# A change to a kernel

A Trainium2 kernel in raw Bass. Each change is traced through the code before it is run; then its result is given, and at the end why.

## The kernel

This version passes the check below. Parts that the changes do not touch are left out, as marked.

~~~python
import numpy as np
import concourse.bass as bass
import concourse.mybir as mybir
from concourse.alu_op_type import AluOpType as ALU
from contextlib import ExitStack
F32 = mybir.dt.float32
R32 = mybir.dt.float32r
I32 = mybir.dt.int32
U32 = mybir.dt.uint32
BF16 = mybir.dt.bfloat16
ACT = mybir.ActivationFunctionType
AX = mybir.AxisListType
P = 128
B, L, D = 64, 64, 256
TOK = B * L
H, DH = 16, 16
# ... lines 17 to 23 stand in the diff
NG = TOK // GTOK
NCTX = 64
NE, TOPK, HID = 16, 4, 176
REST, HALF = HID - P, P // 2
HEAD = HID - HALF
CLIP = 54
DROP = NCTX - CLIP + 1
SLOTS = TOK + P
# ... lines 32 to 34 left out
N_OUT = TOK + P + N_PAD
N_TILES = TOK * TOPK // P + NE - 1
# ... lines 37 to 39 left out
FLY = 3
PIECES = 12
def open_flows(eng, flows):
    for flow in flows:
        if flow.lead:
            eng.sem_inc(flow.sem, flow.lead * flow.per)
class Flow:
    def __init__(self, sem, per=1, lead=1):
        self.sem, self.per, self.lead = sem, per, lead
    def sig(self, ins):
        ins.then_inc(self.sem, 1)
    def wait(self, eng, n, j=None):
        v = (n + self.lead) * self.per + (self.per if j is None else j)
        if not (isinstance(v, int) and v <= self.lead * self.per):
            eng.wait_ge(self.sem, v)
def attention_phase(nc, t, prefetch, prefetch_rows):
    ctx = ExitStack()
# ... lines 57 to 64 stand in the diff
            return sems[-1]
        ctx.callback(nc.all_engine_barrier)
        ctx.callback(nc.clear_and_free_semaphores, sems)
        flows = []
# ... lines 69 to 272 stand in the diff
                nonlocal c
# ... lines 274 to 421 stand in the diff
        self.grown, self.picked = sb("grown", [NE, NG, NE]), sb("picked", [NE, 2, NG, NE])
        self.count, self.begun_i = sb("count", [NE, 2, NG]), sb("begun_i", [NE, 2, NG], I32)
        self.begun, self.total = sb("begun", [NE, 2, NG]), sb("total", [NE, 2])
        self.opens, self.end = sb("opens", [NE, 1]), sb("tiles_end", [NE, 1])
        self.past, self.weight = sb("past", [NE, N_TILES]), sb("tile_weight", [NE, 2])
        self.inside, self.reach = sb("inside", [NE, N_TILES], BF16), sb("reach", [NE, NG, N_TILES], BF16)
        self.limit, self.step = sb("limit", [NE, NG]), sb("step", [NE, NG + 1], BF16)
        self.e, self.start = sb("tile_e", [1, N_TILES]), sb("tile_start", [1, N_TILES])
        self.s_in, self.s_v, self.s_p = sem("tt_in"), sem("tt_v"), sem("tt_p")
    TILES, PAST, REACH = 9, 11, 26
    def load(self, eng, t):
        eng.dma_start(self.number[:, :], t["number"]).then_inc(self.s_in, 16)
    def on_vector(self, nc, eng, hist, ident, bank, side, table, before, pad_at, s_pad_at):
        v = nc.vector
        k = [0]
        def link(ins):
            k[0] += 1
            ins.then_inc(self.s_v, 1)
            eng.wait_ge(self.s_v, k[0])
# ... lines 441 to 477 left out
    def on_tensor(self, nc, eng, tri, ones, bank, side):
        eng.wait_ge(self.s_v, self.TILES)
        nc.tensor.matmul(bank[0:NE, 0:1], tri[0:NE, 0:NE], self.total[:, 0:1], start=True, stop=True).then_inc(self.s_p, 1)
# ... lines 481 to 487 left out
        for g in range(NG):
            last = nc.tensor.matmul(sums, self.step[:, g + 1:g + 2], self.reach[:, g, :], start=False, stop=g == NG - 1)
        last.then_inc(self.s_p, 1)
class CrossInputs:
    LOADS = 19
    ZEROS = 3
    def __init__(self, sb, sem, place):
# ... lines 495 to 500 left out
        self.tri, self.ident = sb("tri", [P, P]), sb("identb", [P, P])
# ... lines 502 to 504 left out
        self.x1 = place[:, 0:NX1 * G].rearrange("p (g t d) -> p g t d", g=NX1, t=GT)
        self.ct = place[:, 5 * G:7 * G].rearrange("p (g c n) -> p g c n", g=2, c=DC)
        self.s_w, self.s_pad = sem("sb_w"), sem("sb_pad")
        self.s_ct = [sem(f"sb_ct{k}") for k in range(2)]
        self.s_x1 = [sem(f"sb_x1{k}") for k in range(NX1)]
    def load_x1(self, eng, t, n):
        eng.dma_start(self.x1[:, n % NX1, :, :], t["x1g"][n, :, :, :].rearrange("t p d -> p t d")).then_inc(self.s_x1[n % NX1], 16)
    def load(self, eng, t):
        pairs = [(tile[:, :, :], t[n][:, 0:tile.shape[2]].rearrange("(c p) o -> p c o", p=P)) for tile, n in (
# ... lines 514 to 527 left out
        eng.dma_start(t["out"][TOK:TOK + P, :], t["pads"][0:P, 0:D]).then_inc(self.s_pad, 16)
        eng.dma_start(t["out"][TOK + P:N_OUT, :], t["pads"][P:P + N_PAD, 0:D]).then_inc(self.s_pad, 16)
def cross_phase(nc, t, keep):
    ctx = ExitStack()
    with ctx:
        def sb(name, shape, dt=F32):
            return ctx.enter_context(nc.sbuf_tensor(name, shape, dt))
        sems = []
        def sem(name):
            sems.append(nc.alloc_semaphore(name))
            return sems[-1]
        ctx.callback(nc.all_engine_barrier)
        ctx.callback(nc.clear_and_free_semaphores, sems)
        flows = []
        def flow(name, per=1, lead=1):
            flows.append(Flow(sem(name), per, lead))
            return flows[-1]
        R = [ctx.enter_context(nc.psum_tensor(f"bank{k}", [P, 512], F32)) for k in range(8)]
        pre = keep["pre"]
        wq, wo, wrest, w1s, w3s, w2s, w2rest, gb, scal, tri, ident, ct = (
# ... lines 548 to 554 left out
        place = keep["w13_hi"][:, :, :, :].bitcast(F32).rearrange("p c e h -> p (c e h)")
        late = keep["w2"][:, 0, :, :, :].bitcast(F32).rearrange("p c e d -> p (c e d)")
        G = GT * D
        x1 = pre.x1
# ... lines 559 to 565 left out
        mv = sb("mvb", [P, 2, GT, 2])
        ve = sb("ve", [P, 2, GT])
        rstd = sb("rstd", [P, 2, GT])
        nm = sb("nmb", [P, 2, GT])
        mx = sb("mxb", [P, GT])
# ... lines 571 to 575 left out
        pr = sb("prb", [P, GT, NCTX])
        prt = sb("prt", [P, GT, P])
        den = sb("denb", [P, GT])
        rden = sb("rdenb", [P, GT])
# ... lines 580 to 593 left out
        s_settled, s_coef, s_init = (sem(n) for n in ("sb_settled", "sb_coef", "sb_init"))
        s_cb, s_pads = sem("sb_cb"), sem("sb_pads")
        s_x1 = pre.s_x1
        f_out = [flow(f"fb_out{k}", 32) for k in range(NX2)]
        s_sc = [sem(f"fb_sc{k}") for k in range(FLY)]
# ... lines 599 to 603 left out
        def settle(eng):
            eng.sem_inc(s_settled, 1)
# ... lines 606 to 611 left out
        def norm(tag, src, xh, in_ready, out_free):
            i = 0 if tag == "A" else 1
            fst, frs, fxh = f["st" + tag], f["rs"], f["xh" + tag]
            lag = 2 * i
            def stats(eng, n):
# ... lines 617 to 628 left out
            def apply(eng, n):
                frs.wait(eng, n + lag)
                out_free(eng, n)
                for k in range(GT):
                    last = nc.scalar.activation(xh(n)[:, k, :], src(n)[:, k, :], ACT.Identity,
# ... lines 634 to 660 left out
            def link(ins):
                f["rs"].sig(ins)
                c[0] += 1
                f["rs"].wait(eng, m, c[0])
# ... lines 665 to 671 left out
            f["rs"].sig(v.scalar_tensor_tensor(nm[:, k, :], mv[:, k, :, 0], -1.0, y, ALU.mult, ALU.mult))
# ... lines 673 to 729 left out
        def expo(eng, n):
            f["neg"].wait(eng, n)
            f["pm"].wait(eng, n - 1)
            f["ex"].sig(nc.scalar.activation(ex[:, :, :], neg[:, :, :], ACT.Exp, scale=-1.0))
# ... lines 734 to 800 left out
        LG, RK, TOT = 0, GT * NE, 2 * GT * NE
        RESTS = slice(0, REST)
        GATED, GATES = slice(P // 2, P // 2 + REST), slice(P - NE, P)
# ... lines 804 to 828 left out
            def link(ins, wait=True):
                f["rt"].sig(ins)
                c[0] += 1
                if wait:
                    f["rt"].wait(eng, n, c[0])
# ... lines 834 to 990 left out
        order = dict(
            t=[(1, sc_mm), (2, t_c), (3, sh_mm), (1, p_t), (0, t_a), (1, y_mm), (2, rest_mm), (0, at_mm(1)), (2, l_t),
               (0, at_mm(0)), (0, bp_mm), (2, rk_mm), (3, ys_mm(0)), (3, ys_mm(1)), (2, table_mm)],
            v=[(1, negs), (1, tops), (1, masks), (-1, stA), (3, split_lo(range(0, 4))), (1, x2_), (1, stC),
               (-1, root, NG + 2), (2, choose), (3, hs_), (3, split_lo(range(4, 7))), (2, shares), (2, spread), (2, hsr_),
               (3, xf_(0)), (3, xf_(1)), (2, table), (3, split_lo(range(7, NE)))],
# ... lines 997 to 999 left out
        def run(eng, who):
            for i in range(-1, NG + LAST):
                for stage, what, *count in order[who]:
                    if 0 <= i - stage < (count[0] if count else NG):
                        what(eng, i - stage)
        block = ctx.enter_context(nc.Block())
# ... lines 1006 to 1029 left out
        def _(eng):
            nc.gpsimd.memset(rows[:, :, :, ID:ROW], 0.0).then_inc(s_init, 1)
            nc.gpsimd.memset(prt[:, :, :], 0.0).then_inc(s_init, 1)
            nc.gpsimd.memset(hsr[:, :, :], 0.0).then_inc(s_init, 1)
            eng.wait_ge(s_init, 3)
            eng.wait_ge(s_pad, 16 * pre.ZEROS)
            run(eng, "g")
        @block.scalar
        def _(eng):
            eng.wait_ge(s_w, 16 * pre.LOADS)
            nc.scalar.activation(cf[:, 0:1], scal[:, 2:3], ACT.Exp, scale=-1.0).then_inc(s_coef, 1)
            nc.scalar.activation(cf[:, 1:2], scal[:, 3:4], ACT.Exp).then_inc(s_coef, 1)
            eng.wait_ge(s_init, 3)
            run(eng, "s")
# ... lines 1044 to 1049 left out
            def link(ins):
                k[0] += 1
                ins.then_inc(s_coef, 1)
                eng.wait_ge(s_coef, k[0])
# ... lines 1054 to 1068 left out
        def _(eng):
            eng.wait_ge(s_w, 16 * pre.LOADS)
            eng.wait_ge(s_cb, 3)
            run(eng, "t")
def expert_phase(nc, t, keep):
    ctx = ExitStack()
    with ctx:
        def sb(name, shape, dt=F32):
            return ctx.enter_context(nc.sbuf_tensor(name, shape, dt))
        def sem(name):
            return ctx.enter_context(nc.semaphore(name))
        U, YB, AHEAD, BULK = 16, 8, 13, 8
        table, w13, w2 = keep["table"], keep["w13"], keep["w2"]
        R = [ctx.enter_context(nc.psum_tensor(f"cbank{k}", [P, 512], F32)) for k in range(8)]
        ident = keep["pre"].ident
        before = keep["before"]
        xg = sb("xg", [P, U, ROW])
        w13_hi, w13_lo = keep["w13_hi"], w13.bitcast(R32)
        xt_hi, xt_lo = sb("xtc_hi", [P, 2, DC, P], R32), sb("xtc_lo", [P, 2, DC, P], R32)
# ... lines 1088 to 1093 left out
        s_settled, s_done = sem("sc_settled"), sem("sc_done")
        s_e = [sem(f"sc_e{k}") for k in range(U)]
        f_o = [Flow(sem(f"sc_o{k}"), 16, 0) for k in range(U)]
        f = {n: Flow(sem("fc_" + n)) for n in ("t", "t_hi", "t_ev", "h", "h2", "hh", "sg", "st", "st_hi", "st_ev", "y", "y_ev")}
        s_hi, s_lo = sem("sc_hi"), sem("sc_lo")
        def settle(eng):
            eng.sem_inc(s_settled, 1)
        def split_hi(eng, n, p):
            if n < NE:
                nc.scalar.activation(w2_hi[:, :, n, :], w2_lo[:, :, n, :].bitcast(F32), ACT.Copy).then_inc(s_hi, 1)
        def split_lo(eng, n, p):
            if n < NE:
                eng.wait_ge(s_hi, n + 1)
                nc.vector.tensor_tensor(w2_lo[:, :, n, :], w2_lo[:, :, n, :].bitcast(F32), w2_hi[:, :, n, :].bitcast(F32),
                                        ALU.subtract).then_inc(s_lo, 1)
        def landed(eng, n):
            f_o[n % U].wait(eng, n // U)
            eng.sem_inc(s_done, 1)
        def load(eng, n, p):
            start = eng.value_load(table[0:1, n, 0:1], min_val=0, max_val=N_ROWS - P)
            if n >= AHEAD:
                landed(eng, n - AHEAD)
            eng.dma_start(xg[:, p, :], t["xs"][bass.ds(start, P), :]).then_inc(s_e[p], 16)
        def t_mm(eng, n, p):
            eng.wait_ge(s_e[p], 16 * (n // U + 1))
            f["t_ev"].wait(eng, n - 2)
            for ch in range(DC):
                last = nc.tensor.transpose(R[p % 2][:, ch * P:(ch + 1) * P], xg[:, p, ch * P:(ch + 1) * P], ident[:, :])
# ... lines 1122 to 1126 left out
        def accumulate(out, pairs):
            for j, (stationary, moving) in enumerate(pairs):
                last = nc.tensor.matmul(out, stationary, moving, start=j == 0, stop=j == len(pairs) - 1)
            return last
# ... lines 1131 to 1205 left out
        def scatter(eng, n, p):
# ... lines 1207 to 1212 left out
            nc.gpsimd.indirect_dma_start(t["out"], bass.IndirectOffsetOnAxis(ap=xg[:, p, ID:ID + 1].bitcast(U32), axis=0),
                                         yw[:, p % YB, :], None, compute_op=ALU.add).then_inc(f_o[p].sem, 16)
        DEPTH = 8
# ... lines 1216 to 1221 left out
        def run(eng, who):
            mine = sorted((o for o in plan if o[1] == who), key=lambda o: o[0])
            for i in range(N_TILES + DEPTH):
                for _, _, stage, what in mine:
                    n = i - stage
                    if 0 <= n < N_TILES:
                        what(eng, n, n % U)
        block = ctx.enter_context(nc.Block())
        @block.sync
        def _(eng):
            open_flows(eng, list(f.values()) + f_o)
            eng.sem_inc(s_done, 1)
            run(eng, "y")
            for n in range(N_TILES - AHEAD, N_TILES):
                landed(eng, n)
        @block.gpsimd
        def _(eng):
            run(eng, "g")
        @block.scalar
        def _(eng):
            run(eng, "s")
        @block.vector
        def _(eng):
            run(eng, "v")
        @block.tensor
        def _(eng):
            run(eng, "t")
def decoder_layer(nc, t):
    with ExitStack() as ctx:
        def sb(name, shape, dt=F32):
            return ctx.enter_context(nc.sbuf_tensor(name, shape, dt))
        def sem(name):
            return ctx.enter_context(nc.semaphore(name))
        t = dict(t)
        for name, shape in (("x1", (TOK, D)), ("xs", (N_ROWS, ROW))):
            t[name] = nc.dram_tensor(name + "_scratch", shape, F32, kind="Internal").ap()
        for name in ("x1", "out"):
            t[name + "g"] = t[name][0:TOK, :].rearrange("(g t p) d -> g t p d", t=GT, p=P)
        w13_hi = sb("w13_hi", [P, DC, NE, 2 * HID], R32)
        pre = CrossInputs(sb, sem, w13_hi[:, :, :, :].bitcast(F32).rearrange("p c e h -> p (c e h)"))
        keep = dict(w13_hi=w13_hi, pre=pre, base=pre.base, table=sb("table", [1, N_TILES, 3], I32),
                    before=sb("before", [1, N_TILES], I32), pad_at=sb("pad_at", [1, NE], I32),
                    **{n: sem(n + "_exp") for n in ("s_w", "s_pad_at", "s_hi", "s_lo")})
        attention_phase(nc, dict(t, x1=t["x1"].rearrange("(g p a) d -> g p a d", p=P, a=WIN)), lambda eng: pre.load(eng, t),
                        lambda eng: [pre.load_x1(eng, t, n) for n in range(NX1)])
        keep.update(w13=sb("w13", [P, DC, NE, 2 * HID]), w2=sb("w2", [P, 2, 2, NE, D], R32))
        cross_phase(nc, t, keep)
        expert_phase(nc, t, keep)
def arrange(i):
    def flip(a):
        return np.ascontiguousarray(a.T)
    f32 = np.float32
# ... lines 1274 to 1280 stand in the diff
    w2r = i["L0_ffn_w2_routed"].transpose(1, 0, 2)
    one = {n: i["L0_xattn_" + n].reshape(1, 1) for n in ("beta_q", "beta_k", "gate", "log_tau")}
    return dict(
        x=np.ascontiguousarray(i["x"].reshape(GRP, P // WIN, WIN, STRIDE, D).transpose(0, 1, 3, 2, 4)).reshape(GRP, P, WIN, D),
        wq=flip(i["L0_attn_wq"]), wk=flip(i["L0_attn_wk"]), wv=flip(i["L0_attn_wv"]), wo=flip(i["L0_attn_wo"]),
        g=flip(i["L0_attn_g"].reshape(DC, P)),
        ident=np.eye(P, dtype=f32), ones=np.ones((P, P), f32), tri=np.triu(np.ones((P, P), f32), 1),
        bias=np.ascontiguousarray(np.broadcast_to(bias[None, :, None], (P, WIN, H))),
        ctx_t=np.ascontiguousarray(i["ctx_2048"].reshape(NG, GTOK, DC, P).transpose(0, 3, 2, 1)),
        xwq=np.ascontiguousarray(i["L0_xattn_W_qkv"][:D]), xwo=flip(i["L0_xattn_W_o"]), wrest=wrest,
        gb=i["L0_ffn_gate_b"], w1s=i["L0_ffn_w1_shared"], w3s=i["L0_ffn_w3_shared"], w2s=i["L0_ffn_w2_shared"],
        w13r=np.ascontiguousarray(np.concatenate([i["L0_ffn_w1_routed"], i["L0_ffn_w3_routed"]], axis=2)
                                  .reshape(NE, DC, P, 2 * HID).transpose(1, 2, 0, 3)),
        w2r=np.stack([w2r[0:P], np.concatenate([w2r[HEAD:HID], w2r[HEAD:HID]])]),
        ids=np.ascontiguousarray((token.T[:, None, :] + GTOK * np.arange(NG)[None, :, None]).astype(np.int32)), pads=pads,
        bases=np.ascontiguousarray(np.broadcast_to((SLOTS * np.arange(NE)).astype(f32), (P, NE))),
# ... lines 1297 to 1310 left out
~~~

## The check

Each version is built for the chip and then run in the instruction-level simulator with its race detector on. The run must end, and the outputs must be finite and agree with the reference within bounds. A version can fail by a data race, a semaphore race, a deadlock, NaN or inf, wrong values, a read of memory that it has not written, or a refusal by the build. The simulator fills memory that was never written with NaN and refuses most reads of bytes that still belong to an earlier tile.

## Change 1, to the kernel above

~~~diff
--- before.py
+++ after.py
@@ -17,7 +17,8 @@
 STRIDE = WIN = 8
 DC = D // P
 GRP = TOK // (P * WIN)
-SHARE = 0.55
+PAIRS = TOK // (2 * P)
+QUAD, XR, KR, PVR = 4, 12, 11, 3
 LN_EPS, RMS_EPS = 1e-5, 1e-6
 GT = 4
 GTOK = GT * P
@@ -57,8 +58,6 @@
     with ctx:
         def sb(name, shape, dt=F32):
             return ctx.enter_context(nc.sbuf_tensor(name, shape, dt))
-        def pb(name, shape):
-            return ctx.enter_context(nc.psum_tensor(name, shape, F32))
         sems = []
         def sem(name):
             sems.append(nc.alloc_semaphore(name))
@@ -69,204 +68,304 @@
         def flow(name, per=1, lead=1):
             flows.append(Flow(sem(name), per, lead))
             return flows[-1]
-        XB = WIN
         w_raw = sb("w_raw", [P, 4, DC, D])
-        w_neg = sb("w_neg", [P, DC, D])
-        wq_f = sb("wq_f", [P, DC, D])
         wqk, wq_lo = sb("wqk", [P, DC, 2 * D], R32), sb("wq_lo", [P, DC, D], R32)
         wv_t, wo_t = sb("wv_t", [P, DC, D], R32), sb("wo_t", [P, DC, D])
         g_col = sb("g_col", [P, DC])
-        ident = sb("ident", [P, P])
-        ones = sb("ones", [P, P])
+        ident, ones = sb("ident", [P, P]), sb("ones", [P, P])
         bias_t = sb("bias_t", [P, WIN, H])
-        wsum = sb("wsum", [P, 4])
-        wscale = sb("wscale", [P, 4])
-        whalf = sb("whalf", [P, 4])
-        wnhalf = sb("wnhalf", [P, 4])
-        qk_scale = sb("qk_scale", [P, 1])
-        vo_scale = sb("vo_scale", [P, 1])
-        power = sb("power", [P, 2])
-        x_in = sb("x_in", [P, XB, D])
-        stats = sb("stats", [P, 2, 6])
-        mv = sb("mv", [P, WIN, 2])
-        rs = sb("rs", [P, WIN, 4])
-        rq = sb("rq", [P, WIN, 1])
+        wsum, wscale, whalf, wnhalf = (sb(n, [P, 4]) for n in ("wsum", "wscale", "whalf", "wnhalf"))
+        qk_scale, vo_scale = sb("qk_scale", [P, 1]), sb("vo_scale", [P, 1])
+        power = sb("power", [P, 2, 2 * QUAD])
+        x = sb("x_ring", [P, XR, 2, D])
+        stats = sb("stats", [P, 2, 2, 6])
+        mv = sb("mv", [P, 2 * PAIRS, 2])
+        ve, rs = sb("a_ve", [P, 2, 2 * PAIRS]), sb("a_rs", [P, 2, 2 * PAIRS])
+        nm, rs1, rq = (sb(n, [P, 2 * PAIRS]) for n in ("nm", "rs1", "rq"))
         xh = sb("xh", [P, 2, D])
-        u = sb("u", [P, WIN, D])
-        qk = sb("qk", [P, 2, WIN, 2, D])
-        v_sb = sb("v_sb", [P, 2, WIN, D])
-        prod = sb("prod", [P, 2, WIN, D])
-        sraw = sb("sraw", [P, 2, WIN, H])
-        nm, rs1 = sb("nm", [P, WIN, 1]), sb("rs1", [P, WIN, 1])
-        xt_hi, xt_lo = sb("xt_hi", [P, 2, DC, P], R32), sb("xt_lo", [P, 2, DC, P], R32)
+        k_sb, v_sb = sb("k_sb", [P, 2, KR, D]), sb("v_sb", [P, 2, KR, D])
+        prod = sb("prod", [P, 2, WIN, H, DH + 1])
+        xt_hi, xt_lo = (sb(n, [P, 2, 2, DC, P], R32) for n in ("xt_hi", "xt_lo"))
         xt_f, ot = sb("xt_f", [P, 2, DC, P]), sb("ot", [P, 2, DC, P])
-        sc = sb("sc", [P, WIN, H])
-        mx = sb("mx", [P, H])
-        pr = sb("pr", [P, 2, WIN, H])
-        den = sb("den", [P, H])
-        rden = sb("rden", [P, H])
-        pv = sb("pv", [P, 2, WIN, D])
-        ps_t = pb("ps_t", [P, 512])
-        ps_qk = pb("ps_qk", [P, 512])
-        ps_v = pb("ps_v", [P, 512])
-        ps_o = pb("ps_o", [P, 512])
-        ps_p = pb("ps_p", [P, 512])
-        s_const = sem("s_const")
-        s_settled = sem("s_settled")
-        s_wraw = sem("s_wraw")
-        s_init = sem("s_init")
-        s_wsum = sem("s_wsum")
-        s_wtot = sem("s_wtot")
-        s_wq = sem("s_wq")
-        s_pool0 = sem("s_pool0")
-        s_x = [sem(f"s_x{k}") for k in range(XB)]
-        f_st = [flow(f"f_st{k}", 16) for k in range(WIN)]
-        f_stat, f_rstd, f_xh = flow("f_stat", 4), flow("f_rstd"), flow("f_xh")
-        f_rq = flow("f_rq", 2)
-        f_u, f_tr, f_hi, f_lo = flow("f_u"), flow("f_tr"), flow("f_hi", 2), flow("f_lo")
-        f_pqk, f_qk, f_v, f_nm = flow("f_pqk"), flow("f_qk"), flow("f_v"), flow("f_nm", 2)
-        f_prod_g = flow("f_prod_g")
-        f_prod, f_sm, f_exp = flow("f_prod", 2), flow("f_sm", 3), flow("f_exp")
-        f_pn, f_pv, f_o = flow("f_pn", 3), flow("f_pv"), flow("f_o")
-        f_ot, f_p, f_x1 = flow("f_ot"), flow("f_p"), flow("f_x1")
+        mx = sb("mx", [P, 2, H])
+        sc, pr = sb("sc", [P, 2, 2, WIN, H]), sb("pr", [P, 2, 2, WIN, H])
+        pv = sb("pv", [P, PVR, WIN, D])
+        w_neg, wq_f = pv[:, 0, 0:DC, :], pv[:, 0, DC:2 * DC, :]
+        ps_t, ps_v, ps_p, ps_s = (ctx.enter_context(nc.psum_tensor(n, [P, 512], F32)) for n in ("ps_t", "ps_v", "ps_p", "ps_s"))
+        ps_qk = ctx.enter_context(nc.psum_tensor("ps_qk", [P, 2, 512], F32))
+        ps_q = ctx.enter_context(nc.psum_tensor("ps_q", [P, 2, 512], F32))
+        def two(bank):
+            return bank[:, :].rearrange("p (t d) -> p t d", t=2)
+        def two_t(bank):
+            return bank[:, :].rearrange("p (t c n) -> p t c n", t=2, c=DC)
+        sraw = ps_s[:, 0:2 * WIN * H].rearrange("p (t l h) -> p t l h", t=2, l=WIN)
+        den = ps_s[:, 2 * WIN * H:2 * WIN * H + 2 * H].rearrange("p (t h) -> p t h", t=2)
+        rden = ps_s[:, 2 * WIN * H + 2 * H:2 * WIN * H + 4 * H].rearrange("p (t h) -> p t h", t=2)
+        s_const, s_wraw, s_wsum, s_wtot, s_wq, s_wqk, s_bias, s_pool0, s_settled = (sem(n) for n in (
+            "s_const", "s_wraw", "s_wsum", "s_wtot", "s_wq", "s_wqk", "s_bias", "s_pool0", "s_settled"))
+        s_x = [sem(f"s_x{k}") for k in range(XR)]
+        f_st = [flow(f"f_st{k}", 16) for k in range(XR)]
+        f_bn, f_ve, f_root = flow("f_bn", 4), flow("f_ve", 2), flow("f_root", 5)
+        f_xh, f_u, f_tr, f_hi, f_lo = flow("f_xh"), flow("f_u"), flow("f_tr"), flow("f_hi", 2), flow("f_lo")
+        f_pqk, f_ev, f_prod, f_sm, f_exp = flow("f_pqk"), flow("f_ev", 3), flow("f_prod", 2), flow("f_sm", 2), flow("f_exp")
+        f_pn, f_pv, f_o, f_ot, f_p, f_x1 = flow("f_pn", 3), flow("f_pv", 2), flow("f_o", 2), flow("f_ot"), flow("f_p"), flow("f_x1")
         def settle(eng):
             eng.sem_inc(s_settled, 1)
-        N_CONST = 3
-        w_ready = 12
-        STAT, NORM, TRANS, QKV, PROD, SOFT, PV, OT, PROJ = range(9)
-        DEPTH = PROJ
-        def run(eng, step):
-            for a in range(WIN):
-                step(0, a, lambda k, a=a: a >= k)
-            with eng.Fori(1, GRP) as g:
-                for a in range(WIN):
-                    step(g, a, lambda k: True)
-            for a in range(DEPTH):
-                step(GRP, a, lambda k, a=a: a < k)
-        def at(g, a, k):
-            return 8 * g + (a - k), (a - k) % WIN, g + (a - k) // WIN
+        def place(j):
+            s, p = j // WIN, j % WIN
+            return (KR - WIN) * s + WIN - 1 - p, p + 1
+        Q_READY, K_READY, V_READY, O_READY = 4, 12, 14, 16
+        def look(eng, j):
+            e = nc.vector
+            eng.wait_ge(s_x[j % XR], 16 * (j // XR + 1))
+            f_bn.wait(eng, j - 2)
+            for a in range(2):
+                f_bn.sig(e.bn_stats(stats[:, j % 2, a, :], x[:, j % XR, a, :]))
+            f_bn.wait(eng, j, 2)
+            for a in range(2):
+                f_bn.sig(e.bn_aggr(mv[:, 2 * j + a, :], stats[:, j % 2, a, :]))
+            if j % QUAD == QUAD - 1:
+                b = j // QUAD
+                s = slice(2 * QUAD * b, 2 * QUAD * (b + 1))
+                f_bn.wait(eng, j)
+                f_ve.sig(e.tensor_scalar(ve[:, 0, s], mv[:, s, 1], LN_EPS, None, ALU.add))
+                f_ve.sig(e.tensor_scalar(ve[:, 1, s], mv[:, s, 1], 1 + RMS_EPS, RMS_EPS * LN_EPS, ALU.mult, ALU.add))
+        def look_ahead(eng, i):
+            for j in {0: (QUAD, QUAD + 1), 1: (QUAD + 2, QUAD + 3)}.get(i, (i + QUAD + 2,)):
+                if j < PAIRS:
+                    look(eng, j)
+        def root(eng, b):
+            e = nc.gpsimd
+            s = slice(2 * QUAD * b, 2 * QUAD * (b + 1))
+            f_ve.wait(eng, b)
+            settle(eng)
+            f_root.sig(e.tensor_tensor(rs[:, :, s], ve[:, :, s], power[:, :, :], ALU.pow))
+            f_root.wait(eng, b, 1)
+            f_root.sig(e.scalar_tensor_tensor(nm[:, s], mv[:, s, 0], -1.0, rs[:, 0, s], ALU.mult, ALU.mult))
+            f_root.sig(e.tensor_scalar(rs1[:, s], rs[:, 0, s], 1.0, None, ALU.add))
+            eng.wait_ge(s_wq, Q_READY)
+            f_root.sig(e.scalar_tensor_tensor(rq[:, s], ve[:, 0, s], qk_scale[:, 0:1], rs[:, 0, s], ALU.mult, ALU.mult))
+            f_root.wait(eng, b, 4)
+            f_root.sig(e.tensor_tensor(rq[:, s], rq[:, s], rs[:, 1, s], ALU.mult))
+        def root_at(eng, i):
+            if i in (2, QUAD + 2, 2 * QUAD + 2):
+                root(eng, (i + 2) // QUAD)
+        def normed(eng, j):
+            f_root.wait(eng, j // QUAD, 2)
+            f_tr.wait(eng, j - 1)
+            for a in range(2):
+                m = 2 * j + a
+                last = nc.scalar.activation(xh[:, a, :], x[:, j % XR, a, :], ACT.Identity, bias=nm[:, m:m + 1], scale=rs[:, 0, m:m + 1])
+            f_xh.sig(last)
+        def residual(eng, j):
+            f_root.wait(eng, j // QUAD, 3)
+            f_xh.wait(eng, j)
+            f_bn.wait(eng, j)
+            settle(eng)
+            for a in range(2):
+                m = 2 * j + a
+                last = nc.scalar.activation(x[:, j % XR, a, :], x[:, j % XR, a, :], ACT.Identity, bias=nm[:, m:m + 1], scale=rs1[:, m:m + 1])
+            f_u.sig(last)
+        def turn(eng, j):
+            f_xh.wait(eng, j)
+            f_ot.wait(eng, j - 6)
+            for a in range(2):
+                for ch in range(DC):
+                    last = nc.tensor.transpose(two_t(ps_t)[:, a, ch, :], xh[:, a, ch * P:(ch + 1) * P], ident[:, :])
+            f_tr.sig(last)
+        def turned(eng, j):
+            f_tr.wait(eng, j)
+            f_pqk.wait(eng, j - 2)
+            f_hi.sig(nc.scalar.activation(xt_hi[:, j % 2, :, :, :], two_t(ps_t), ACT.Copy))
+            f_lo.wait(eng, j - 1)
+            f_hi.sig(nc.scalar.activation(xt_f[:, :, :, :], two_t(ps_t), ACT.Copy))
+        def low(eng, j):
+            f_hi.wait(eng, j)
+            f_pqk.wait(eng, j - 2)
+            f_lo.sig(nc.gpsimd.tensor_tensor(xt_lo[:, j % 2, :, :, :], xt_f[:, :, :, :], xt_hi[:, j % 2, :, :, :].bitcast(F32),
+                                             ALU.subtract))
+        def qkv(eng, j):
+            e = nc.tensor
+            if j == 0:
+                eng.wait_ge(s_wq, V_READY)
+            f_hi.wait(eng, j)
+            f_lo.wait(eng, j)
+            f_ev.wait(eng, j - 1)
+            for a in range(2):
+                o, v = ps_qk[:, a, :], ps_v[:, a * D:(a + 1) * D]
+                for ch in range(DC):
+                    hi, lo = xt_hi[:, j % 2, a, ch, :], xt_lo[:, j % 2, a, ch, :]
+                    e.matmul(o, hi, wqk[:, ch, :], start=ch == 0, stop=False)
+                    e.matmul(o[:, 0:D], hi, wq_lo[:, ch, :], start=False, stop=False)
+                    e.matmul(v, hi, wv_t[:, ch, :], start=ch == 0, stop=False)
+                    e.matmul(o, lo, wqk[:, ch, :], start=False, stop=ch == DC - 1)
+                    last = e.matmul(v, lo, wv_t[:, ch, :], start=False, stop=ch == DC - 1)
+            f_pqk.sig(last)
+        def evicted(eng, j):
+            at, _ = place(j)
+            f_root.wait(eng, j // QUAD)
+            f_pqk.wait(eng, j)
+            f_prod.wait(eng, j - 2, 1)
+            for a in range(2):
+                m = 2 * j + a
+                last = nc.scalar.activation(ps_q[:, j % 2, a * D:(a + 1) * D], ps_qk[:, a, 0:D], ACT.Identity, scale=rq[:, m:m + 1])
+            f_ev.sig(last)
+            if j >= KR:
+                f_prod.wait(eng, WIN - 1, 1)
+            f_ev.sig(nc.scalar.activation(k_sb[:, :, at, :], ps_qk[:, :, D:2 * D], ACT.Copy))
+            if j >= KR:
+                f_pv.wait(eng, WIN - 1)
+            f_ev.sig(nc.scalar.activation(v_sb[:, :, at, :], two(ps_v), ACT.Copy))
+        def scores(eng, j):
+            e = nc.vector
+            at, w = place(j)
+            if j == 0:
+                eng.wait_ge(s_bias, 2)
+            f_ev.wait(eng, j, 2)
+            f_prod.wait(eng, j - 1)
+            f_prod.sig(e.tensor_tensor(
+                prod[:, :, 0:w, :, 0:DH], k_sb[:, :, at:at + w, :].rearrange("p t l (h d) -> p t l h d", h=H),
+                ps_q[:, j % 2, :].rearrange("p (t h d) -> p t h d", t=2, h=H).unsqueeze(2).to_broadcast([P, 2, w, H, DH]), ALU.mult))
+            f_prod.wait(eng, j, 1)
+            f_sm.wait(eng, j - 1)
+            f_prod.sig(e.tensor_reduce(sraw[:, :, 0:w, :], prod[:, :, 0:w, :, :], AX.X, ALU.add))
+            f_prod.wait(eng, j)
+            f_sm.sig(e.tensor_reduce(mx[:, :, :], sraw[:, :, 0:w, :].rearrange("p t l h -> p t h l"), AX.X, ALU.max))
+            f_sm.wait(eng, j, 1)
+            f_exp.wait(eng, j - 2)
+            f_sm.sig(e.tensor_tensor(sc[:, j % 2, :, 0:w, :], sraw[:, :, 0:w, :],
+                                     mx[:, :, :].unsqueeze(2).to_broadcast([P, 2, w, H]), ALU.subtract))
+        def expo(eng, j):
+            _, w = place(j)
+            f_sm.wait(eng, j)
+            f_pv.wait(eng, j - 2)
+            f_exp.sig(nc.scalar.activation(pr[:, j % 2, :, 0:w, :], sc[:, j % 2, :, 0:w, :], ACT.Exp))
+        def weigh(eng, j):
+            e = nc.vector
+            _, w = place(j)
+            p = pr[:, j % 2, :, 0:w, :]
+            f_exp.wait(eng, j)
+            f_pn.wait(eng, j - 1)
+            f_pn.sig(e.tensor_reduce(den, p.rearrange("p t l h -> p t h l"), AX.X, ALU.add))
+            f_pn.wait(eng, j, 1)
+            f_pn.sig(e.reciprocal(rden, den))
+            f_pn.wait(eng, j, 2)
+            f_pn.sig(e.tensor_tensor(p, p, rden.unsqueeze(2).to_broadcast([P, 2, w, H]), ALU.mult))
+        def values(eng, j):
+            at, w = place(j)
+            f_pn.wait(eng, j)
+            f_ev.wait(eng, j)
+            for a in range(2):
+                m = 2 * j + a
+                if m >= PVR:
+                    f_o.wait(eng, (m - PVR) // 2, (m - PVR) % 2 + 1)
+                f_pv.sig(nc.gpsimd.tensor_tensor(
+                    pv[:, m % PVR, 0:w, :].rearrange("p l (h d) -> p l h d", h=H),
+                    v_sb[:, a, at:at + w, :].rearrange("p l (h d) -> p l h d", h=H),
+                    pr[:, j % 2, a, 0:w, :].unsqueeze(3).to_broadcast([P, w, H, DH]), ALU.mult))
+        def out_t(eng, j):
+            _, w = place(j)
+            if j + 5 < PAIRS:
+                f_hi.wait(eng, j + 5)
+            f_ot.wait(eng, j - 1)
+            for a in range(2):
+                m = 2 * j + a
+                f_pv.wait(eng, j, a + 1)
+                for ch in range(DC):
+                    for l in range(w):
+                        last = nc.tensor.matmul(two_t(ps_t)[:, a, ch, :], pv[:, m % PVR, l, ch * P:(ch + 1) * P], ident[:, :],
+                                                is_transpose=True, start=l == 0, stop=l == w - 1)
+                f_o.sig(last)
+        def out_te(eng, j):
+            f_o.wait(eng, j)
+            f_p.wait(eng, j - 1)
+            f_ot.sig(nc.scalar.activation(ot[:, :, :, :], two_t(ps_t), ACT.Copy))
+        def proj(eng, j):
+            if j == 0:
+                eng.wait_ge(s_wq, O_READY)
+            f_ot.wait(eng, j)
+            f_x1.wait(eng, j - 1)
+            for a in range(2):
+                for ch in range(DC):
+                    last = nc.tensor.matmul(ps_p[:, a * D:(a + 1) * D], ot[:, a, ch, :], wo_t[:, ch, :], start=ch == 0, stop=ch == DC - 1)
+            f_p.sig(last)
+        def add(eng, j):
+            f_p.wait(eng, j)
+            f_u.wait(eng, j)
+            f_x1.sig(nc.vector.scalar_tensor_tensor(x[:, j % XR, :, :], two(ps_p), vo_scale[:, 0:1], x[:, j % XR, :, :], ALU.mult, ALU.add))
+        def pair_rows(name, j):
+            s, p = j // WIN, j % WIN
+            return t[name][2 * s:2 * s + 2, :, p, :].rearrange("g p d -> p g d")
+        def load(eng, j):
+            f_st[j % XR].wait(eng, j // XR - 1)
+            eng.dma_start(x[:, j % XR, :, :], pair_rows("x", j)).then_inc(s_x[j % XR], 16)
+        def store(eng, j):
+            f_x1.wait(eng, j)
+            eng.dma_start(pair_rows("x1", j), x[:, j % XR, :, :]).then_inc(f_st[j % XR].sem, 16)
+        DEPTH = 8
+        order = dict(
+            t=[(1, turn), (7, proj), (6, out_t), (2, qkv)],
+            s=[(1, turned), (6, out_te), (0, normed), (1, residual), (4, expo), (2, evicted)],
+            v=[(3, scores), (7, add), (0, look_ahead), (4, weigh)],
+            g=[(1, low), (0, root_at), (5, values)])
+        def run(eng, who):
+            for i in range(PAIRS + DEPTH):
+                for stage, what in order[who]:
+                    if 0 <= i - stage < PAIRS:
+                        what(eng, i - stage)
         block = ctx.enter_context(nc.Block())
         @block.sync
         def _(eng):
             open_flows(eng, flows)
+            for j in range(QUAD):
+                load(eng, j)
+            eng.dma_start(ident[:, :], t["ident"]).then_inc(s_const, 16)
+            for j in range(QUAD, 2 * QUAD):
+                load(eng, j)
+            prefetch(eng)
+            for j in range(2 * QUAD, XR):
+                load(eng, j)
+            for j in range(PAIRS - XR):
+                store(eng, j)
+                load(eng, j + XR)
+            for j in range(PAIRS - XR, PAIRS):
+                store(eng, j)
+                if j == WIN + 2:
+                    for k in range(WIN):
+                        f_st[k].wait(eng, 0)
+                    prefetch_rows(eng)
+            for k in range(XR):
+                f_st[k].wait(eng, (PAIRS - 1 - k) // XR)
+        @block.gpsimd
+        def _(eng):
+            nc.gpsimd.memset(power[:, :, :], -0.5).then_inc(s_pool0, 1)
+            eng.wait_ge(s_pool0, 1)
+            root(eng, 0)
+            run(eng, "g")
+        @block.scalar
+        def _(eng):
+            e = nc.scalar
             for i, name in enumerate(("wq", "wk", "wv", "wo")):
                 eng.dma_start(w_raw[:, i, :, :], t[name].rearrange("(c p) o -> p c o", p=P)).then_inc(s_wraw, 16)
+            eng.dma_start(ones[:, :], t["ones"]).then_inc(s_wraw, 16)
             eng.dma_start(g_col[:, :], t["g"]).then_inc(s_wraw, 16)
-            eng.dma_start(ident[:, :], t["ident"]).then_inc(s_const, 16)
-            eng.dma_start(bias_t[:, :, :], t["bias"]).then_inc(s_const, 16)
-            eng.dma_start(ones[:, :], t["ones"]).then_inc(s_const, 16)
-            def load(g, a):
-                f_u.wait(eng, 8 * (g - 1) + a)
-                eng.dma_start(x_in[:, a, :], t["x"][g, :, a, :]).then_inc(s_x[a], 16)
-            def store(g, a):
-                f_x1.wait(eng, 8 * g + a)
-                eng.dma_start(t["x1"][g, :, a, :], u[:, a, :]).then_inc(f_st[a].sem, 16)
-            for g in range(2):
-                for a in range(WIN):
-                    load(g, a)
-                if g == 0:
-                    prefetch(eng)
-            with eng.Fori(2, GRP) as g:
-                for a in range(WIN):
-                    store(g - 2, a)
-                    load(g, a)
-            for a in range(WIN):
-                f_st[a].wait(eng, GRP - 3)
-            prefetch_rows(eng)
-            with eng.Fori(GRP - 2, GRP) as g:
-                for a in range(WIN):
-                    store(g, a)
-            for a in range(WIN):
-                f_st[a].wait(eng, GRP - 1)
-        def pool_share(v):
-            return max(1, round(v * SHARE)) if v > 1 else 0
-        def products(e, q, gg, lo, hi):
-            return e.tensor_tensor(prod[:, q % 2, lo:hi, :], qk[:, gg % 2, lo:hi, 1, :],
-                                   qk[:, gg % 2, q, 0, :].unsqueeze(1).to_broadcast([P, hi - lo, D]), ALU.mult)
-        @block.gpsimd
-        def _(eng):
-            e = nc.gpsimd
-            e.memset(power[:, :], -0.5).then_inc(s_pool0, 1)
-            eng.wait_ge(s_pool0, 1)
-            def step(g, a, valid):
-                if valid(PROD):
-                    m, q, gg = at(g, a, PROD)
-                    if pool_share(q + 1):
-                        f_qk.wait(eng, m)
-                        f_prod.wait(eng, m - 2)
-                        settle(eng)
-                        f_prod_g.sig(products(e, q, gg, 0, pool_share(q + 1)))
-                if valid(PV):
-                    n, p, gg = at(g, a, PV)
-                    w = p + 1
-                    f_pn.wait(eng, n)
-                    f_v.wait(eng, n)
-                    f_o.wait(eng, n - 2)
-                    settle(eng)
-                    f_pv.sig(e.tensor_tensor(
-                        pv[:, p % 2, 0:w, :].rearrange("p b (h d) -> p b h d", h=H),
-                        v_sb[:, gg % 2, 0:w, :].rearrange("p b (h d) -> p b h d", h=H),
-                        pr[:, p % 2, 0:w, :].unsqueeze(3).to_broadcast([P, w, H, DH]), ALU.mult))
-                if valid(TRANS):
-                    n, p, _ = at(g, a, TRANS)
-                    f_hi.wait(eng, n)
-                    f_pqk.wait(eng, n - 2)
-                    f_lo.sig(e.tensor_tensor(xt_lo[:, p % 2, :, :], xt_f[:, p % 2, :, :],
-                                             xt_hi[:, p % 2, :, :].bitcast(F32), ALU.subtract))
-                if valid(STAT):
-                    n, p, _ = at(g, a, STAT)
-                    f_stat.wait(eng, n)
-                    f_rq.wait(eng, n - 8)
-                    f_rstd.sig(e.tensor_tensor(rs[:, p, 2:4], rs[:, p, 0:2], power[:, :], ALU.pow))
-            run(eng, step)
-        @block.scalar
-        def _(eng):
-            e = nc.scalar
+            eng.dma_start(bias_t[:, :, :], t["bias"]).then_inc(s_wraw, 16)
+            eng.wait_ge(s_wraw, 16 * 7)
+            for i in range(4):
+                e.activation(prod[:, :, :, :, :].rearrange("p t l h d -> p (t l h d)")[:, 0:DC * D],
+                             w_raw[:, i, :, :].rearrange("p c o -> p (c o)"), ACT.Abs, accum_out=wsum[:, i:i + 1]).then_inc(s_wsum, 1)
             eng.wait_ge(s_wq, 9)
-            e.activation(wqk[:, :, 0:D], wq_f[:, :, :], ACT.Copy).then_inc(s_wq, 1)
-            def step(g, a, valid):
-                if valid(SOFT):
-                    n, p, _ = at(g, a, SOFT)
-                    w = p + 1
-                    f_sm.wait(eng, n)
-                    f_pv.wait(eng, n - 2)
-                    f_exp.sig(e.activation(pr[:, p % 2, 0:w, :], sc[:, 0:w, :], ACT.Exp))
-                if valid(OT):
-                    n, p, _ = at(g, a, OT)
-                    f_o.wait(eng, n)
-                    f_p.wait(eng, n - 2)
-                    f_ot.sig(e.activation(ot[:, p % 2, :, :], ps_o[:, 0:256].rearrange("p (c n) -> p c n", c=DC), ACT.Copy))
-                if valid(TRANS):
-                    n, p, _ = at(g, a, TRANS)
-                    f_tr.wait(eng, n)
-                    f_pqk.wait(eng, n - 2)
-                    f_lo.wait(eng, n - 2)
-                    src = ps_t[:, 0:256].rearrange("p (c n) -> p c n", c=DC)
-                    f_hi.sig(e.activation(xt_hi[:, p % 2, :, :], src, ACT.Copy))
-                    f_hi.sig(e.activation(xt_f[:, p % 2, :, :], src, ACT.Copy))
-                if valid(NORM):
-                    n, p, _ = at(g, a, NORM)
-                    f_nm.wait(eng, n)
-                    f_tr.wait(eng, n - 2)
-                    f_xh.sig(e.activation(xh[:, p % 2, :], x_in[:, p, :], ACT.Identity, bias=nm[:, p, :], scale=rs[:, p, 2:3]))
-                if valid(QKV):
-                    n, p, gg = at(g, a, QKV)
-                    f_pqk.wait(eng, n)
-                    f_prod.wait(eng, n - 5)
-                    f_qk.sig(e.activation(qk[:, gg % 2, p, :, :], ps_qk[:, :].rearrange("p (c n) -> p c n", c=2), ACT.Copy))
-                    f_pv.wait(eng, n - 5)
-                    f_v.sig(e.activation(v_sb[:, gg % 2, p, :], ps_v[:, 0:256], ACT.Copy))
-                if valid(TRANS):
-                    n, p, gg = at(g, a, TRANS)
-                    f_st[p].wait(eng, gg - 1)
-                    f_u.sig(e.activation(u[:, p, :], x_in[:, p, :], ACT.Identity, bias=nm[:, p, :], scale=rs1[:, p, :]))
-            run(eng, step)
+            e.activation(wqk[:, :, 0:D], wq_f[:, :, :], ACT.Copy).then_inc(s_wqk, 1)
+            run(eng, "s")
         @block.vector
         def _(eng):
             e = nc.vector
-            eng.wait_ge(s_wraw, 80)
-            e.tensor_reduce(wsum[:, :], w_raw[:, :, :, :].rearrange("p w c o -> p w (c o)"), AX.X, ALU.add,
-                            apply_absolute_value=True).then_inc(s_wsum, 1)
+            for j in range(QUAD):
+                look(eng, j)
+            eng.wait_ge(s_wraw, 16 * 7)
+            eng.wait_ge(s_wsum, 4)
+            for a in range(2):
+                e.tensor_copy(prod[:, a, :, :, DH], bias_t[:, :, :]).then_inc(s_bias, 1)
             eng.wait_ge(s_wtot, 1)
             c = 0
             def link(ins):
@@ -274,148 +373,34 @@
                 c += 1
                 ins.then_inc(s_wq, 1)
                 eng.wait_ge(s_wq, c)
-            link(e.tensor_scalar(wscale[:, :], ps_t[:, 0:4], 1.0 / (D * D), 1e-5, ALU.mult, ALU.max))
+            def ternary(i, out):
+                link(e.tensor_scalar(w_neg[:, :, :], w_raw[:, i, :, :], wnhalf[:, i:i + 1], None, ALU.is_lt))
+                link(e.scalar_tensor_tensor(out, w_raw[:, i, :, :], whalf[:, i:i + 1], w_neg[:, :, :], ALU.is_gt, ALU.subtract))
+            link(e.tensor_scalar(wscale[:, :], ps_p[:, 0:4], 1.0 / (D * D), 1e-5, ALU.mult, ALU.max))
             link(e.tensor_scalar(whalf[:, :], wscale[:, :], 0.5, None, ALU.mult))
             link(e.tensor_scalar(wnhalf[:, :], wscale[:, :], -0.5, None, ALU.mult))
             link(e.tensor_scalar(qk_scale[:, :], wscale[:, 0:1], wscale[:, 1:2], DH ** -0.5, ALU.mult, ALU.mult))
+            assert c == Q_READY
             link(e.tensor_tensor(vo_scale[:, :], wscale[:, 2:3], wscale[:, 3:4], ALU.mult))
-            link(e.tensor_scalar(w_neg[:, :, :], w_raw[:, 0, :, :], wnhalf[:, 0:1], None, ALU.is_lt))
-            link(e.scalar_tensor_tensor(wq_f[:, :, :], w_raw[:, 0, :, :], whalf[:, 0:1], w_neg[:, :, :],
-                                        ALU.is_gt, ALU.subtract))
+            ternary(0, wq_f[:, :, :])
             for ch in range(DC):
                 link(e.tensor_scalar(wq_f[:, ch, :], wq_f[:, ch, :], g_col[:, ch:ch + 1], None, ALU.mult))
-            eng.wait_ge(s_wq, 10)
-            c = 10
+            ternary(1, wqk[:, :, D:2 * D])
+            eng.wait_ge(s_wqk, 1)
             link(e.tensor_tensor(wq_lo[:, :, :], wq_f[:, :, :], wqk[:, :, 0:D].bitcast(F32), ALU.subtract))
-            for i, w in enumerate((wqk[:, :, D:2 * D], wv_t[:, :, :], wo_t[:, :, :]), 1):
-                link(e.tensor_scalar(w_neg[:, :, :], w_raw[:, i, :, :], wnhalf[:, i:i + 1], None, ALU.is_lt))
-                link(e.scalar_tensor_tensor(w, w_raw[:, i, :, :], whalf[:, i:i + 1], w_neg[:, :, :],
-                                            ALU.is_gt, ALU.subtract))
-            assert c == 17
-            def step(g, a, valid):
-                if valid(SOFT):
-                    n, p, _ = at(g, a, SOFT)
-                    w = p + 1
-                    f_prod.wait(eng, n)
-                    f_exp.wait(eng, n - 1)
-                    f_rq.wait(eng, n)
-                    f_sm.sig(e.scalar_tensor_tensor(
-                        sc[:, 0:w, :], sraw[:, p % 2, 0:w, :], rq[:, p, :],
-                        bias_t[:, WIN - w:WIN, :], ALU.mult, ALU.add))
-                if valid(STAT):
-                    k, r, gg = at(g, a, STAT)
-                    eng.wait_ge(s_x[r], 16 * (gg + 1))
-                    f_stat.wait(eng, k - 2)
-                    f_stat.sig(e.bn_stats(stats[:, r % 2, :], x_in[:, r, :]))
-                if valid(SOFT):
-                    f_sm.wait(eng, n, 1)
-                    f_sm.sig(e.tensor_reduce(mx[:, :], sc[:, 0:w, :].rearrange("p b h -> p h b"), AX.X, ALU.max))
-                if valid(NORM):
-                    m, q, _ = at(g, a, NORM)
-                    f_rstd.wait(eng, m)
-                    f_u.wait(eng, m - 7)
-                    f_nm.sig(e.tensor_scalar(rs1[:, q, :], rs[:, q, 2:3], 1.0, None, ALU.add))
-                    f_nm.sig(e.tensor_scalar(nm[:, q, :], mv[:, q, 0:1], rs[:, q, 2:3], -1.0, ALU.mult, ALU.mult))
-                    f_sm.wait(eng, m - 8)
-                    f_rq.sig(e.tensor_scalar(rq[:, q, :], rs[:, q, 3:4], rs[:, q, 0:1], rs[:, q, 2:3],
-                                             ALU.mult, ALU.mult))
-                if valid(SOFT):
-                    f_sm.wait(eng, n, 2)
-                    f_sm.sig(e.tensor_tensor(sc[:, 0:w, :], sc[:, 0:w, :],
-                                             mx[:, :].unsqueeze(1).to_broadcast([P, w, H]), ALU.subtract))
-                if valid(NORM):
-                    f_rq.wait(eng, m, 1)
-                    f_rq.sig(e.tensor_scalar(rq[:, q, :], rq[:, q, :], qk_scale[:, :], None, ALU.mult))
-                if valid(PROD):
-                    m, q, gg = at(g, a, PROD)
-                    v = q + 1
-                    f_qk.wait(eng, m)
-                    f_prod.wait(eng, m - 2)
-                    f_prod.sig(products(e, q, gg, pool_share(v), v))
-                if valid(STAT):
-                    f_stat.wait(eng, k, 1)
-                    f_rstd.wait(eng, k - 8)
-                    f_rq.wait(eng, k - 8)
-                    settle(eng)
-                    f_stat.sig(e.bn_aggr(mv[:, r, :], stats[:, r % 2, :]))
-                if valid(SOFT):
-                    f_exp.wait(eng, n)
-                    f_pn.wait(eng, n - 1)
-                    f_pn.sig(e.tensor_reduce(den[:, :], pr[:, p % 2, 0:w, :].rearrange("p b h -> p h b"), AX.X, ALU.add))
-                if valid(STAT):
-                    f_stat.wait(eng, k, 2)
-                    f_stat.sig(e.tensor_scalar(rs[:, r, 0:1], mv[:, r, 1:2], LN_EPS, None, ALU.add))
-                    f_stat.sig(e.tensor_scalar(rs[:, r, 1:2], mv[:, r, 1:2], 1 + RMS_EPS, RMS_EPS * LN_EPS,
-                                               ALU.mult, ALU.add))
-                if valid(SOFT):
-                    f_pn.wait(eng, n, 1)
-                    f_pn.sig(e.reciprocal(rden[:, :], den[:, :]))
-                if valid(PROJ):
-                    k, r, _ = at(g, a, PROJ)
-                    f_p.wait(eng, k)
-                    f_x1.sig(e.scalar_tensor_tensor(u[:, r, :], ps_p[:, 0:256], vo_scale[:, 0:1], u[:, r, :],
-                                                    ALU.mult, ALU.add))
-                if valid(SOFT):
-                    f_pn.wait(eng, n, 2)
-                    f_pn.sig(e.tensor_tensor(pr[:, p % 2, 0:w, :], pr[:, p % 2, 0:w, :],
-                                             rden[:, :].unsqueeze(1).to_broadcast([P, w, H]), ALU.mult))
-                if valid(PROD):
-                    f_prod.wait(eng, m, 1)
-                    if pool_share(q + 1):
-                        f_prod_g.wait(eng, (WIN - 1) * gg + q - 1)
-                    f_sm.wait(eng, m - 2, 1)
-                    f_prod.sig(e.tensor_reduce(sraw[:, q % 2, 0:v, :], prod[:, q % 2, 0:v, :].rearrange("p b (h d) -> p b h d", h=H),
-                                               AX.X, ALU.add))
-            run(eng, step)
+            assert c == K_READY
+            ternary(2, wv_t[:, :, :])
+            assert c == V_READY
+            ternary(3, wo_t[:, :, :])
+            assert c == O_READY
+            run(eng, "v")
         @block.tensor
         def _(eng):
-            e = nc.tensor
-            eng.wait_ge(s_const, 16 * N_CONST)
-            eng.wait_ge(s_wsum, 1)
-            e.matmul(ps_t[:, 0:4], ones[:, :], wsum[:, :], start=True, stop=True).then_inc(s_wtot, 1)
-            eng.wait_ge(s_wq, 17)
-            def accumulate(out, pairs):
-                for j, (stationary, moving) in enumerate(pairs):
-                    last = e.matmul(out, stationary, moving, start=j == 0, stop=j == len(pairs) - 1)
-                return last
-            def step(g, a, valid):
-                if valid(OT):
-                    n, p, _ = at(g, a, OT)
-                    f_pv.wait(eng, n)
-                    f_ot.wait(eng, n - 1)
-                    for ch in range(DC):
-                        for b in range(p + 1):
-                            last = e.matmul(ps_o[:, ch * P:(ch + 1) * P], pv[:, p % 2, b, ch * P:(ch + 1) * P],
-                                            ident[:, :], is_transpose=True, start=b == 0, stop=b == p)
-                    f_o.sig(last)
-                if valid(TRANS):
-                    n, p, _ = at(g, a, TRANS)
-                    f_xh.wait(eng, n)
-                    f_hi.wait(eng, n - 1)
-                    for ch in range(DC):
-                        last = e.transpose(ps_t[:, ch * P:(ch + 1) * P], xh[:, p % 2, ch * P:(ch + 1) * P], ident[:, :])
-                    f_tr.sig(last)
-                if valid(PROJ):
-                    n, p, _ = at(g, a, PROJ)
-                    f_ot.wait(eng, n)
-                    f_x1.wait(eng, n - 1)
-                    f_p.sig(accumulate(ps_p[:, 0:D], [
-                        (ot[:, p % 2, ch, :], wo_t[:, ch, :]) for ch in range(DC)]))
-                if valid(QKV):
-                    n, p, _ = at(g, a, QKV)
-                    f_hi.wait(eng, n)
-                    f_lo.wait(eng, n)
-                    f_v.wait(eng, n - 1)
-                    hi = [xt_hi[:, p % 2, ch, :] for ch in range(DC)]
-                    lo = [xt_lo[:, p % 2, ch, :] for ch in range(DC)]
-                    for ch in range(DC):
-                        e.matmul(ps_qk[:, :], hi[ch], wqk[:, ch, :], start=ch == 0, stop=False)
-                        e.matmul(ps_qk[:, 0:D], hi[ch], wq_lo[:, ch, :], start=False, stop=False)
-                        e.matmul(ps_v[:, 0:D], hi[ch], wv_t[:, ch, :], start=ch == 0, stop=False)
-                        e.matmul(ps_qk[:, :], lo[ch], wqk[:, ch, :], start=False, stop=ch == DC - 1)
-                        last = e.matmul(ps_v[:, 0:D], lo[ch], wv_t[:, ch, :], start=False, stop=ch == DC - 1)
-                    f_pqk.sig(last)
-            run(eng, step)
+            eng.wait_ge(s_wraw, 16 * 7)
+            eng.wait_ge(s_const, 16)
+            eng.wait_ge(s_wsum, 4)
+            nc.tensor.matmul(ps_p[:, 0:4], ones[:, :], wsum[:, :], start=True, stop=True).then_inc(s_wtot, 1)
+            run(eng, "t")
 class TileTable:
     def __init__(self, sb, sem):
         self.number = sb("number", [NE, N_TILES])
@@ -1274,7 +1259,7 @@
     token = np.arange(GT)[:, None] * P + np.arange(P)[None, :]
     pads = np.zeros((P + N_PAD, ROW), f32)
     pads[:, ID] = np.arange(TOK, N_OUT, dtype=np.int32).view(f32)
-    lag = np.arange(WIN - 1, -1, -1)
+    lag = np.arange(WIN)
     bias = (-0.5 * np.log(STRIDE * lag + 1.0)).astype(f32)
     wrest = np.concatenate([i["L0_ffn_w3_shared"][:, P:], np.zeros((D, P // 2 - REST), f32), i["L0_ffn_w1_shared"][:, P:],
                             flip(i["L0_ffn_gate_w"])], axis=1).astype(f32)
~~~

### Trace

1. Hunks in order.
   - Constants: `SHARE` goes. `PAIRS = 4096 // 256 = 16`, `QUAD, XR, KR, PVR = 4, 12, 11, 3` arrive.
   - Attention buffers: a 12-slot ring `x`, `k_sb` and `v_sb` of 11 slots, `prod` with a 17th column, `pv` of 3 slots, and `w_neg`/`wq_f` as views of `pv` slot 0.
   - PSUM: four one-bank tensors plus `ps_qk` and `ps_q` of two banks each.
   - Flows: `f_bn` per 4, `f_ve` 2, `f_root` 5, `f_ev` 3, `f_prod` 2, `f_sm` 2, `f_pn` 3, `f_pv` 2, `f_o` 2.
   - The schedule is a static `run` over `i` in 0..23 with per-engine stage lists.
   - DMA: pair loads and stores. Setup: `Abs` with `accum_out`, renumbered `s_wq`. Host: `lag = np.arange(WIN)`.

2. PSUM banks. Four single banks and two pairs make 8, the whole of PSUM. `ps_s` holds `sraw` 256, `den` 32 and `rden` 32 columns, 320 of 512, touched by the Vector engine only. `den` and `rden` are never both inputs of one instruction: the reciprocal reads `den` alone, and the product reads `p` from SBUF and `rden` from PSUM. That respects the one-PSUM-input rule for VectorE.

3. Do TensorE and ScalarE meet in `ps_t`? `turn(1)` has no wait on `f_hi` of 0, only `f_xh.wait(eng, 1)`. ScalarE's list at i=1 is `turned(0)`, then `normed(1)`, and the Trainium skill's PSUM page makes that queue strict FIFO, so `f_xh` of 1 follows the reads of `turned(0)`. Later, `out_t(j)` waits `f_hi` of j+5 and `turn(j)` waits `f_ot` of j-6. At i=6 `turn(5)` precedes `out_t(0)`, which waits `f_hi` of 5. At i=7 `turn(6)` waits `f_ot` of 0. The bank alternates in order.

4. Accumulation groups. In `qkv` the `a` loop is outermost, so the `ps_v` group for a=0 stops before the `start` of a=1 clears that bank's bits. `ps_qk[:, a, :]` has a bank per `a`. In `out_t` and `proj` the groups are sequential. No open group loses its bits.

5. K/V ring and bias. `place(j)` gives `at = 3s+7-p`, `w = p+1`. j=0 uses slot 7, j=7 slots 0..7, j=8 slot 10, j=10 slot 8, j=11 slot 7 again. `if j >= KR: f_prod.wait(eng, WIN - 1, 1)` and `f_pv.wait(eng, WIN - 1)` guard slot 7, whose last group-0 users are `scores(7)` and `values(7)`. Index l=0 is now lag 0, which matches `lag = np.arange(WIN)`. Indices agree.

6. Setup counts. `s_wraw` gets wq, wk, wv, wo, ones, g, bias: 7 DMAs, 112. `s_wq`: 4 links reach Q_READY; the vo scale makes 5, `ternary(0)` 7, the two g multiplications 9, and ScalarE waits 9. `ternary(1)` gives 11, `wq_lo` 12 = K_READY, then 14 and 16. `prod` is scratch for `Abs`; the bias copy waits `s_wsum` 4, and `scores` writes only `0:DH`, leaving column 16 intact. `w_neg` in `pv` slot 0 is last read by link 16, while `values(0)` depends on `qkv(0)`, which waits only V_READY = 14. Does anything else order them? `values(0)` needs `f_pn` of 0, signalled by the Vector engine in `run`, which begins after link 16. Closed.

7. Roots. `root(0)` needs `look` 0..3, done by the Vector engine before its weight setup. It also waits `s_wq` 4, reached because ScalarE's `Abs` and the totals matmul need no root. `root_at` fires at i=2, 6, 10 for b=1, 2, 3. `look_ahead` gives 4,5 at i=0; 6,7 at i=1; then i+6: 8 at i=2, 11 at i=5, 15 at i=9. Each root's inputs come one step earlier in the schedule, provided the loads exist.

8. Do the loads exist? The sync queue issues 0..3, 4..7 and `range(2 * QUAD, XR)` = 8..11, filling all 12 slots. Then comes `for j in range(PAIRS - XR)`, which is `store(0)`, `load(12)`, `store(1)`, `load(13)` and so on. `load(12)` runs `f_st[j % XR].wait(eng, j // XR - 1)`, that is `f_st[0]` for use 0, the completion of `store(0)`. `store(0)` first runs `f_x1.wait(eng, 0)`.

9. Who signals `f_x1` of 0? Only `add(0)`, by `f_x1.sig(nc.vector.scalar_tensor_tensor(...))`, listed as `(7, add)` and hence at i=7 on the Vector engine.

10. When is pair 12 looked at? The list is `v=[(3, scores), (7, add), (0, look_ahead), (4, weigh)]`.
    - At i=5: `scores(2)`, `look(11)` on `s_x[11]` at 16 (loaded up front), `weigh(1)`.
    - At i=6: `scores(3)`, no `add` because 6-7 is negative, then `look_ahead(6)`. The dictionary has only keys 0 and 1, so j = 6+4+2 = 12, and 12 < 16 passes the guard. `look(12)` runs `eng.wait_ge(s_x[0], 16 * (12 // 12 + 1))`, a wait for 32.
    - At i=7, only after that: `scores(4)`, `add(0)`.

11. Could `s_x[0]` reach 32 otherwise? Its increments are 16 from `load(0)` and 16 from `load(12)`. `load(12)` needs `store(0)`, which needs `add(0)`, which stands behind `look(12)` on the same in-order instruction stream. The `lead` credit of `open_flows` does not help: `s_x` is a plain semaphore outside `flows`, and `f_x1` of 0 needs value 2 with only 1 credited. The cycle is closed: Vector `look(12)` → sync `load(12)` → `store(0)` → Vector `add(0)`.

12. Remaining places. Space: w13_hi is 45056 bytes, and the listed large attention tiles come to about 150000, against roughly 212992 usable. The lines declaring the rest of `CrossInputs` are left out, so the total cannot be formed. The `scores` product folds to at most three free dimensions per operand (t, l·h, d for `prod`; t, l, h·d for `ps_q`). GpSimd `scalar_tensor_tensor` has only SBUF operands; the Trainium skill does not say whether it is accepted there. The repeated `Abs` writes to `prod` are unread scratch on one FIFO engine.

13. Weighing. The wait cycle at i=6 is certain on every schedule and depends only on printed lines. A refusal for space or for the GpSimd form is possible but unsupported. No race or wrong value was found that would be met earlier. The forecast is that the Vector engine stops at `look(12)` and the kernel hangs with 12 pairs loaded and none stored.

Verdict before the run: it deadlocks (chance of passing: 3 in 100).

### Result

The version was refused by the build.

~~~text
ValueError: I-191: Engine Pool is invalid for TensorScalarPtr instruction. Must be DVE. A scalar_tensor_tensor runs only on the Vector engine (DVE), and the compiler refuses the program. Use nc.vector.scalar_tensor_tensor
  line 1250, in decoder_layer: attention_phase(nc, dict(t, x1=t["x1"].rearrange("(g p a) d -> g p a d", p=P, a=WIN)), lambda eng: pre.load(eng, t),
  line 339, in attention_phase: @block.gpsimd
  line 343, in _: root(eng, 0)
  line 144, in root: f_root.sig(e.scalar_tensor_tensor(nm[:, s], mv[:, s, 0], -1.0, rs[:, 0, s], ALU.mult, ALU.mult))
~~~

## Why change 1 failed

Another version passed the same check. Against the failing version (the hunks that bear on the fault; 2 others are left out):

~~~diff
--- before.py
+++ after.py
@@ -80,7 +80,7 @@
         x = sb("x_ring", [P, XR, 2, D])
         stats = sb("stats", [P, 2, 2, 6])
         mv = sb("mv", [P, 2 * PAIRS, 2])
-        ve, rs = sb("a_ve", [P, 2, 2 * PAIRS]), sb("a_rs", [P, 2, 2 * PAIRS])
+        ve, rs = sb("a_ve", [P, 3, 2 * PAIRS]), sb("a_rs", [P, 2, 2 * PAIRS])
         nm, rs1, rq = (sb(n, [P, 2 * PAIRS]) for n in ("nm", "rs1", "rq"))
         xh = sb("xh", [P, 2, D])
         k_sb, v_sb = sb("k_sb", [P, 2, KR, D]), sb("v_sb", [P, 2, KR, D])
@@ -105,7 +105,7 @@
             "s_const", "s_wraw", "s_wsum", "s_wtot", "s_wq", "s_wqk", "s_bias", "s_pool0", "s_settled"))
         s_x = [sem(f"s_x{k}") for k in range(XR)]
         f_st = [flow(f"f_st{k}", 16) for k in range(XR)]
-        f_bn, f_ve, f_root = flow("f_bn", 4), flow("f_ve", 2), flow("f_root", 5)
+        f_bn, f_ve, f_root = flow("f_bn", 4), flow("f_ve", 3), flow("f_root", 6)
         f_xh, f_u, f_tr, f_hi, f_lo = flow("f_xh"), flow("f_u"), flow("f_tr"), flow("f_hi", 2), flow("f_lo")
         f_pqk, f_ev, f_prod, f_sm, f_exp = flow("f_pqk"), flow("f_ev", 3), flow("f_prod", 2), flow("f_sm", 2), flow("f_exp")
         f_pn, f_pv, f_o, f_ot, f_p, f_x1 = flow("f_pn", 3), flow("f_pv", 2), flow("f_o", 2), flow("f_ot"), flow("f_p"), flow("f_x1")
@@ -129,27 +129,29 @@
                 s = slice(2 * QUAD * b, 2 * QUAD * (b + 1))
                 f_bn.wait(eng, j)
                 f_ve.sig(e.tensor_scalar(ve[:, 0, s], mv[:, s, 1], LN_EPS, None, ALU.add))
+                f_ve.sig(e.tensor_scalar(ve[:, 2, s], mv[:, s, 0], -1.0, None, ALU.mult))
                 f_ve.sig(e.tensor_scalar(ve[:, 1, s], mv[:, s, 1], 1 + RMS_EPS, RMS_EPS * LN_EPS, ALU.mult, ALU.add))
         def look_ahead(eng, i):
-            for j in {0: (QUAD, QUAD + 1), 1: (QUAD + 2, QUAD + 3)}.get(i, (i + QUAD + 2,)):
-                if j < PAIRS:
-                    look(eng, j)
+            for j in range(i + 2 if i == 0 else i + 3, min(i + 4, PAIRS)):
+                look(eng, j)
         def root(eng, b):
             e = nc.gpsimd
             s = slice(2 * QUAD * b, 2 * QUAD * (b + 1))
             f_ve.wait(eng, b)
             settle(eng)
-            f_root.sig(e.tensor_tensor(rs[:, :, s], ve[:, :, s], power[:, :, :], ALU.pow))
+            f_root.sig(e.tensor_tensor(rs[:, :, s], ve[:, 0:2, s], power[:, :, :], ALU.pow))
             f_root.wait(eng, b, 1)
-            f_root.sig(e.scalar_tensor_tensor(nm[:, s], mv[:, s, 0], -1.0, rs[:, 0, s], ALU.mult, ALU.mult))
+            f_root.sig(e.tensor_tensor(nm[:, s], ve[:, 2, s], rs[:, 0, s], ALU.mult))
             f_root.sig(e.tensor_scalar(rs1[:, s], rs[:, 0, s], 1.0, None, ALU.add))
-            eng.wait_ge(s_wq, Q_READY)
-            f_root.sig(e.scalar_tensor_tensor(rq[:, s], ve[:, 0, s], qk_scale[:, 0:1], rs[:, 0, s], ALU.mult, ALU.mult))
+            f_root.sig(e.tensor_tensor(rq[:, s], rs[:, 0, s], ve[:, 0, s], ALU.mult))
             f_root.wait(eng, b, 4)
             f_root.sig(e.tensor_tensor(rq[:, s], rq[:, s], rs[:, 1, s], ALU.mult))
+            f_root.wait(eng, b, 5)
+            eng.wait_ge(s_wq, Q_READY)
+            f_root.sig(e.tensor_scalar(rq[:, s], rq[:, s], qk_scale[:, 0:1], None, ALU.mult))
         def root_at(eng, i):
-            if i in (2, QUAD + 2, 2 * QUAD + 2):
-                root(eng, (i + 2) // QUAD)
+            if i % QUAD == QUAD - 1 and i + 1 < PAIRS:
+                root(eng, (i + 1) // QUAD)
         def normed(eng, j):
             f_root.wait(eng, j // QUAD, 2)
             f_tr.wait(eng, j - 1)
~~~

The message names the call in `root`, traced with `e = nc.gpsimd`: `f_root.sig(e.scalar_tensor_tensor(nm[:, s], mv[:, s, 0], -1.0, rs[:, 0, s], ALU.mult, ALU.mult))`. The deciding rule comes from the message: a `scalar_tensor_tensor` runs only on the Vector engine.

The Pool block sets `power` by memset and calls `root(eng, 0)`. Inside it the `tensor_tensor` with `ALU.pow` is accepted, and the next instruction, the one for `nm`, raises the error. A second forbidden call stands three lines below, the one that writes `rq` from `qk_scale[:, 0:1]`. It was never reached.

The repair cures both. VectorE adds `ve[:, 2, s]`, the negated mean, in a third row of `ve`, and Pool forms `nm` by `tensor_tensor`. `rq` becomes two `tensor_tensor` products and a `tensor_scalar` with `qk_scale`. The counts follow: three signals for `f_ve`, six for `f_root`.

In the passing kernel the printed `scalar_tensor_tensor` calls whose engine shows were on VectorE, and Pool's attention work was a memset and `tensor_tensor`.

On a chip. The build refuses this version, so no program exists and nothing reaches a chip.

The trace in hindsight. Step 12 went wrong. It reached the place, "GpSimd `scalar_tensor_tensor` has only SBUF operands", and moved on. Step 13 then called a refusal "unsupported". Legal memory was taken for a legal opcode. The removed code was a warning: its Pool block used only memset and `tensor_tensor`, while `nm` and `rq` were made on VectorE. Step 13 also ranked wrongly, since a refusal comes before any hang.

The hang of steps 8 to 11 holds on recount (not run): `look(12)` at i=6 needs `load(12)`, which needs `add(0)` at i=7. The passing version lacks it: its `look_ahead` gives i+3, so pair 12 comes at i=9.

Step 12 also closed the four overlapping `Abs` writes by FIFO order, though issue order alone does not show that the earlier write is complete when the next one issues. Whether the checker would have objected was not run.

To carry over. When a change moves arithmetic from VectorE to Pool, check each instruction kind against what the builder accepts on Pool, apart from operand memory; `scalar_tensor_tensor` is refused there. Settle such a refusal before ranking any run-time fault.
